# AdaLN block with a gated state scan and top-4 expert FFN

A Trainium2 kernel in Tile, and a series of changes to it. Each change is traced through the code, then its result is given.

The input holds 8 sequences of 512 tokens with 128 channels, cut into 16 chunks of 16 token pairs; chunk c owns schedule slots from `s0` = 16c on. Each function is entered in `todo` by `at` under a key of slot and order, and the loop over `sorted(todo)` calls the keys in rising order and each key's list in the order of entry, so projections of later chunks and the expert FFN of earlier ones share slots with the scan. For pair n of the scan, TensorE opens a PSUM bank of tag `S` for two pairs with `head` times `U`, adds `same` times `pr`, and VectorE in `s_odd` reads the bank, writes the new state into its last columns, and `s_out` copies the bank to SBUF. Buffers rotate by tag: three slots for `L` and for `pr`, two banks for `S`, one bank for `misc`. The waits between engines follow from the reads and writes in the order in which the code makes them.

## The inputs

The reference program's inputs, by name, type and shape:

~~~text
L0_attn_x: float32 [8, 512, 128]
L0_attn_norm_w: float32 [128]
L0_attn_W_v: float32 [128, 128]
L0_attn_W_a: float32 [2176, 128]
L0_attn_W_out: float32 [128, 128]
L0_ffn_router_weight: float32 [8, 128]
L0_ffn_router_bias: float32 [8]
L0_ffn_gate_up_proj: float32 [8, 512, 128]
L0_ffn_gate_up_proj_bias: float32 [8, 512]
L0_ffn_down_proj: float32 [8, 128, 256]
L0_ffn_down_proj_bias: float32 [8, 128]
L0_c: float32 [8, 128]
L0_wmod: float32 [128, 768]
~~~

## The kernel

This version passes the check below.

~~~python
import math
from contextlib import ExitStack
import concourse.bass as bass
import concourse.tile as tile
from concourse import mybir
from concourse.masks import make_identity
from concourse._compat import with_exitstack
F32 = mybir.dt.float32
AF = mybir.ActivationFunctionType
ALU = mybir.AluOpType
AX = mybir.AxisListType
P = 128
EPS = 1e-5
ALPHA = 1.702
LIMIT = 7.0
TOP_K = 4
SILU_MAX = ALPHA * LIMIT / (1.0 + math.exp(-ALPHA * LIMIT))
@with_exitstack
def adaln_block_kernel(
    ctx: ExitStack,
    tc: tile.TileContext,
    x: bass.AP,
    norm_w: bass.AP,
    wa_t: bass.AP,
    wv_t: bass.AP,
    wo_t: bass.AP,
    rw_t: bass.AP,
    r_bias: bass.AP,
    gu_t: bass.AP,
    gu_bias: bass.AP,
    dn_t: bass.AP,
    dn_bias: bass.AP,
    c_in: bass.AP,
    w_mod: bass.AP,
    out: bass.AP,
):
    nc = tc.nc
    B, T, D = x.shape
    H, M = 8, 16
    J = M + 1
    E = rw_t.shape[1]
    I = dn_t.shape[1]
    IC = I // P
    TQ = P // B
    NCH = T // (2 * TQ)
    CW = 2 * P
    NP = NCH * TQ
    NS = NCH // 2
    NW = 2 * CW
    GP = 2
    GW = GP * B
    NG = TQ // GP
    const = ctx.enter_context(tc.tile_pool(name="const", bufs=1))
    xs_p = ctx.enter_context(tc.tile_pool(name="xs", bufs=9))
    tok = ctx.enter_context(tc.tile_pool(name="tok", bufs=2))
    lg_p = ctx.enter_context(tc.tile_pool(name="lg", bufs=3))
    et_p = ctx.enter_context(tc.tile_pool(name="et", bufs=2))
    scan_p = ctx.enter_context(tc.tile_pool(name="scan", bufs=2))
    ffn_p = ctx.enter_context(tc.tile_pool(name="ffn", bufs=2))
    small = ctx.enter_context(tc.tile_pool(name="small", bufs=2))
    dram = ctx.enter_context(tc.tile_pool(name="dram", bufs=2, space=bass.MemoryType.DRAM))
    PS = bass.MemoryType.PSUM
    ps_s = ctx.enter_context(tc.tile_pool(name="ps_s", bufs=2, space=PS))
    ps_mm = ctx.enter_context(tc.tile_pool(name="ps_mm", bufs=2, space=PS))
    ps_gt = ctx.enter_context(tc.tile_pool(name="ps_gt", bufs=2, space=PS))
    ps_dn = ctx.enter_context(tc.tile_pool(name="ps_dn", bufs=1, space=PS))
    ps_misc = ctx.enter_context(tc.tile_pool(name="ps_misc", bufs=1, space=PS))
    def misc_psum(name):
        return ps_misc.tile([P, 512], F32, tag="misc", name=name)
    c_sb = const.tile([B, D], F32, name="c_sb")
    nc.sync.dma_start(c_sb, c_in)
    wmod_sb = ffn_p.tile([P, 6 * D], F32, tag="wB", name="wmod_sb", bufs=1)
    nc.scalar.dma_start(wmod_sb, w_mod)
    xs = {}
    def load_x(c):
        xs[c] = xs_p.tile([P, 2, D], F32, tag="x", name=f"x{c}")
        src = x.rearrange("b (c q k) d -> c k q b d", q=TQ, k=2)
        for k in range(2):
            nc.sync.dma_start(xs[c][:, k, :], src[c, k])
    load_x(0)
    load_x(1)
    nw_sb = const.tile([P, 1], F32, name="nw_sb")
    nc.sync.dma_start(nw_sb, norm_w)
    wav = const.tile([P, (J + 1) * P], F32, name="wav")
    wa_raw = lg_p.tile([P, P, J], F32, tag="L", name="wa_raw")
    nc.scalar.dma_start(wa_raw[:, : P // 2, :], wa_t[:, : P // 2 * J])
    nc.scalar.dma_start(wa_raw[:, P // 2 :, :], wa_t[:, P // 2 * J :])
    nc.scalar.dma_start(wav[:, J * P :], wv_t)
    load_x(2)
    wo_sb = const.tile([P, D], F32, name="wo_sb")
    nc.sync.dma_start(wo_sb, wo_t)
    rw_sb = const.tile([P, E], F32, name="rw_sb")
    nc.scalar.dma_start(rw_sb, rw_t)
    rb_sb = const.tile([P, E], F32, name="rb_sb")
    nc.scalar.dma_start(rb_sb, r_bias.to_broadcast([P, E]))
    gub_sb = const.tile([P, E, 2 * IC], F32, name="gub_sb")
    nc.scalar.dma_start(gub_sb, gu_bias.rearrange("p (e j) -> p e j", e=E))
    dnb_sb = const.tile([E, D], F32, name="dnb_sb")
    nc.scalar.dma_start(dnb_sb, dn_bias)
    gu_sb = const.tile([P, E, 2 * I], F32, name="gu_sb")
    nc.scalar.dma_start(gu_sb, gu_t.rearrange("p (e j) -> p e j", e=E))
    dn_sb = const.tile([P, E * IC, D], F32, name="dn_sb")
    nc.scalar.dma_start(dn_sb, dn_t.rearrange("e (ic p) d -> p (e ic) d", p=P))
    ident = const.tile([P, P], F32, name="ident")
    make_identity(nc, ident)
    same = const.tile([P, P], F32, name="same")
    nc.gpsimd.memset(same, 1.0)
    same3 = same.rearrange("p (h k) -> p h k", k=M)
    nc.gpsimd.affine_select(
        out=same3, in_=same3, compare_op=ALU.is_ge, fill=0.0, base=0,
        pattern=[[-M, H], [0, M]], channel_multiplier=1,
    )
    nc.gpsimd.affine_select(
        out=same3, in_=same3, compare_op=ALU.is_ge, fill=0.0, base=M - 1,
        pattern=[[M, H], [0, M]], channel_multiplier=-1,
    )
    head = const.tile([H, P], F32, name="head")
    nc.gpsimd.memset(head, 1.0)
    head3 = head.rearrange("p (h k) -> p h k", k=M)
    nc.gpsimd.affine_select(
        out=head3, in_=head3, compare_op=ALU.is_equal, fill=0.0, base=0,
        pattern=[[-1, H], [0, M]], channel_multiplier=1,
    )
    state0 = const.tile([P, B], F32, name="state0")
    nc.gpsimd.memset(state0, 0.0)
    mhalf = const.tile([P, 2], F32, name="mhalf")
    nc.gpsimd.memset(mhalf, -0.5)
    lower = const.tile([P, E, E], F32, name="lower")
    nc.gpsimd.memset(lower, 1.0)
    nc.gpsimd.affine_select(
        out=lower, in_=lower, compare_op=ALU.is_gt, fill=0.0, base=0,
        pattern=[[1, E], [-1, E]], channel_multiplier=0,
    )
    mod = const.tile([P, 6, D], F32, name="mod")
    def modulation():
        sil = small.tile([B, D], F32, tag="sil", name="sil", bufs=1)
        nc.scalar.activation(sil, c_sb, AF.Silu)
        psil = misc_psum("psil")
        nc.tensor.transpose(psil[:, :B], sil, ident[:B, :B])
        silT = tok.tile([P, TQ, B], F32, tag="hn", name="silT")
        nc.vector.tensor_copy(silT, psil[:, :B].unsqueeze(1).to_broadcast([P, TQ, B]))
        for half in range(2):
            pmod = misc_psum(f"pmod{half}")
            nc.tensor.matmul(
                pmod[:, : 3 * D],
                silT.rearrange("p t b -> p (t b)"),
                wmod_sb[:, half * 3 * D : (half + 1) * 3 * D],
                start=True, stop=True,
            )
            m3 = mod[:, 3 * half : 3 * half + 3, :]
            nc.scalar.copy(m3.rearrange("p a d -> p (a d)"), pmod[:, : 3 * D])
            nc.vector.tensor_scalar(m3[:, 1, :], m3[:, 1, :], 1.0, None, ALU.add)
            sgn = tok.tile([P, D], F32, tag="sgn", name=f"sgn{half}", bufs=1)
            nc.vector.tensor_scalar(sgn, m3[:, 2, :], 0.0, 2.0, ALU.is_ge, ALU.mult)
            mag = tok.tile([P, D], F32, tag="mag", name=f"mag{half}", bufs=1)
            nc.vector.scalar_tensor_tensor(mag, m3[:, 2, :], -1.0, m3[:, 2, :], ALU.mult, ALU.max)
            nc.vector.tensor_scalar(mag, mag, 0.25, None, ALU.max)
            nc.vector.scalar_tensor_tensor(m3[:, 2, :], sgn, -1.0, mag, ALU.add, ALU.mult)
    def gate_weights(i):
        cols = slice(i * P // 2, (i + 1) * P // 2)
        nc.vector.tensor_copy(
            wav[:, : J * P].rearrange("p (j c) -> p j c", c=P)[:, :, cols],
            wa_raw[:, cols, :].rearrange("p c j -> p j c"),
        )
    ub1_sb = const.tile([P, E, IC], F32, name="ub1_sb")
    gb_sb = const.tile([P, E, IC], F32, name="gb_sb")
    def biases():
        nc.vector.tensor_scalar(ub1_sb, gub_sb[:, :, IC:], 1.0, None, ALU.add)
        nc.vector.tensor_scalar(gb_sb, gub_sb[:, :, :IC], ALPHA, None, ALU.mult)
    def mod_row(i):
        return mod[:, i, :].unsqueeze(1).to_broadcast([P, 2, D])
    todo = {}
    def at(slot, fn, *args, o=5):
        todo.setdefault((slot, o), []).append((fn, args))
    def ln_stats(d, src, tag):
        d["mv"] = small.tile([P, 2, 2], F32, tag="mv" + tag, name="mv" + tag)
        for k in range(2):
            st = small.tile([P, 6], F32, tag="st" + tag, name="st" + tag)
            nc.vector.bn_stats(st, src[:, k, :])
            nc.vector.bn_aggr(d["mv"][:, k, :], st)
        rs = small.tile([P, 2], F32, tag="rs" + tag, name="rs" + tag)
        nc.gpsimd.tensor_scalar(rs, d["mv"][:, :, 1], EPS, None, ALU.add)
        nc.gpsimd.tensor_tensor(rs, rs, mhalf, ALU.pow)
        d["rs"] = rs
    def ln_apply(d, dst, src, tag):
        nm = small.tile([P, 2], F32, tag="nm" + tag, name="nm" + tag)
        nc.vector.scalar_tensor_tensor(
            nm, d["mv"][:, :, 0], -1.0, d["rs"], ALU.mult, ALU.mult
        )
        for k in range(2):
            nc.scalar.activation(
                dst[:, k, :], src[:, k, :], AF.Identity,
                bias=nm[:, k : k + 1], scale=d["rs"][:, k : k + 1],
            )
    def ln_mod(dst, scale_i, shift_i):
        nc.gpsimd.tensor_tensor(dst, dst, mod_row(scale_i), ALU.mult)
        nc.gpsimd.tensor_tensor(dst, dst, mod_row(shift_i), ALU.add)
    G = {}
    def g_ln(c):
        G[c] = g = {}
        ln_stats(g, xs[c], "a")
    def g_h(c):
        g = G[c]
        g["h"] = tok.tile([P, 2, D], F32, tag="h", name=f"h{c}")
        ln_apply(g, g["h"], xs[c], "a")
    def g_mod(c):
        ln_mod(G[c]["h"], 1, 0)
    def g_sq(c):
        g = G[c]
        ms = small.tile([P, 2], F32, tag="ms", name=f"ms{c}")
        for k in range(2):
            sq = tok.tile([P, D], F32, tag="sq", name=f"sq{c}_{k}", bufs=1)
            nc.scalar.activation(sq, g["h"][:, k, :], AF.Square, accum_out=ms[:, k : k + 1])
        rr = small.tile([P, 2], F32, tag="rr", name=f"rr{c}")
        nc.gpsimd.tensor_scalar(rr, ms, 1.0 / D, EPS, ALU.mult, ALU.add)
        nc.gpsimd.tensor_tensor(rr, rr, mhalf, ALU.pow)
        g["rr"] = rr
    def g_hn(c):
        g = G[c]
        g["hn"] = tok.tile([P, 2, D], F32, tag="hn", name=f"hn{c}")
        for k in range(2):
            nc.scalar.activation(
                g["hn"][:, k, :], g["h"][:, k, :], AF.Copy, scale=g["rr"][:, k : k + 1]
            )
    def g_tr(c):
        g = G[c]
        ph = misc_psum(f"ph{c}")
        for k in range(2):
            nc.tensor.transpose(ph[:, k * P : (k + 1) * P], g["hn"][:, k, :], ident)
        g["hnT"] = tok.tile([P, CW], F32, tag="hnT", name=f"hnT{c}")
        nc.scalar.activation(g["hnT"], ph[:, :CW], AF.Copy, scale=nw_sb)
    def g_xg(c):
        g = G[c]
        nc.gpsimd.tensor_tensor(g["h"], g["h"], mod_row(2), ALU.mult)
        nc.gpsimd.tensor_tensor(xs[c], xs[c], g["h"], ALU.add)
    def g_mm(c, b):
        g = G[c]
        if b == 0:
            g["L"] = lg_p.tile([P, J + 1, CW], F32, tag="L", name=f"L{c}")
        pg = ps_mm.tile([P, 2, CW], F32, tag="mm", name=f"pg{c}_{b}")
        for jj in range(2):
            j = 2 * b + jj
            nc.tensor.matmul(
                pg[:, jj, :], wav[:, j * P : (j + 1) * P], g["hnT"], start=True, stop=True
            )
        nc.scalar.copy(g["L"][:, 2 * b : 2 * b + 2, :], pg)
    def half(p, i=None, n=1):
        w = P // n
        return slice(p * P + (i or 0) * w, p * P + ((i or 0) + 1) * w if i is not None else (p + 1) * P)
    def g_max(c, p, i):
        g = G[c]
        if p == 0 and i == 0:
            g["mx"] = tok.tile([P, CW], F32, tag="mx", name=f"mx{c}")
        cols = half(p, i, 2)
        nc.vector.tensor_reduce(
            g["mx"][:, cols], g["L"][:, :J, cols].rearrange("p j t -> p t j"), AX.X, ALU.max
        )
    JP = [(0, 9), (9, J)]
    def g_sub(c, p, i):
        g = G[c]
        j0, j1 = JP[i]
        e = g["L"][:, j0:j1, half(p)]
        nc.gpsimd.tensor_tensor(
            e, e, g["mx"][:, half(p)].unsqueeze(1).to_broadcast([P, j1 - j0, P]), ALU.subtract
        )
    def g_exp(c, p):
        e = G[c]["L"][:, :J, half(p)]
        nc.scalar.activation(e, e, AF.Exp)
    def g_sum(c, p, i):
        g = G[c]
        if p == 0 and i == 0:
            g["z"] = tok.tile([P, CW], F32, tag="z", name=f"z{c}")
        cols = half(p, i, 2)
        nc.vector.tensor_reduce(
            g["z"][:, cols], g["L"][:, :J, cols].rearrange("p j t -> p t j"), AX.X, ALU.add
        )
    def g_rec(c, p):
        z = G[c]["z"][:, half(p)]
        nc.vector.reciprocal(z, z)
    def g_norm(c, p, i):
        g = G[c]
        j0, j1 = JP[i]
        e = g["L"][:, j0:j1, half(p)]
        nc.gpsimd.tensor_tensor(
            e, e, g["z"][:, half(p)].unsqueeze(1).to_broadcast([P, j1 - j0, P]), ALU.mult
        )
        if i == 0:
            u = g["L"][:, 0, half(p)]
            nc.gpsimd.tensor_tensor(u, u, g["L"][:, J, half(p)], ALU.mult)
    def g_et(c, i0, n):
        g = G[c]
        if i0 == 0:
            g["U"] = et_p.tile([H, M, P], F32, tag="U", name=f"U{c}")
            nc.sync.dma_start(g["U"], g["L"][:, 0, half(0)])
            g["ET"] = et_p.tile([P, M, P], F32, tag="ET", name=f"ET{c}")
        for i in range(i0, i0 + n):
            nc.sync.dma_start(g["ET"][:, i, :], g["L"][i :: M, 1:J, half(0)])
    S = {}
    SV = {}
    state = {"s": state0}
    PR = {}
    def s_u(gr):
        c, r = divmod(gr, NG)
        S[gr] = ps_s.tile([P, (M + 1) * GW], F32, tag="S", name=f"S{gr}")
        nc.tensor.matmul(
            S[gr][:, : M * GW].rearrange("p (i w) -> p i w", w=GW),
            head, G[c]["U"][:, :, r * GW : (r + 1) * GW], start=True, stop=False,
            skip_group_check=True,
        )
    def s_even(n):
        c, q = divmod(n, TQ)
        pr = scan_p.tile([P, M, B], F32, tag="pr", name=f"pr{n}", bufs=3)
        nc.vector.tensor_tensor(
            pr, G[c]["ET"][:, :, q * B : (q + 1) * B],
            state["s"].unsqueeze(1).to_broadcast([P, M, B]), ALU.mult,
        )
        sl = n % GP
        nc.tensor.matmul(
            S[n // GP][:, : M * GW].rearrange("p (i w) -> p i w", w=GW)[:, :, sl * B : (sl + 1) * B],
            same, pr, start=False, stop=True, skip_group_check=True,
        )
    def s_odd(n):
        c, q = divmod(n, TQ)
        sl = n % GP
        bank = S[n // GP]
        sm = bank[:, : M * GW].rearrange("p (i w) -> p i w", w=GW)[:, :, sl * B : (sl + 1) * B]
        ed = G[c]["L"][:, :J, P + q * B : P + (q + 1) * B]
        nc.vector.tensor_tensor(ed[:, 1:, :], ed[:, 1:, :], sm, ALU.mult)
        s2 = bank[:, M * GW + sl * B : M * GW + (sl + 1) * B]
        nc.vector.tensor_reduce(s2, ed.rearrange("p j b -> p b j"), AX.X, ALU.add)
        state["s"] = s2
    HG = NG // 2
    def s_out(gr):
        hc, r = divmod(gr, HG)
        if r == 0:
            SV[hc] = scan_p.tile([P, M + 1, HG * GW], F32, tag="SV", name=f"SV{hc}")
        nc.scalar.copy(
            SV[hc][:, :, r * GW : (r + 1) * GW],
            S.pop(gr).rearrange("p (i w) -> p i w", w=GW),
        )
    A = {}
    def a_y(c, hf):
        if hf == 0:
            A[c] = {
                "yP": scan_p.tile([P, P], F32, tag="yP", name=f"yP{c}"),
                "yD": scan_p.tile([P, P], F32, tag="yD", name=f"yD{c}"),
            }
        sv = SV.pop(2 * c + hf)
        cols = slice(hf * P // 2, (hf + 1) * P // 2)
        nc.sync.dma_start(A[c]["yP"][:, cols], sv[::M, :M, :])
        nc.gpsimd.tensor_copy(A[c]["yD"][:, cols], sv[:, M, :])
    def a_mm(c):
        a = A[c]
        a["po"] = misc_psum(f"po{c}")
        for k, y in enumerate((a["yP"], a["yD"])):
            nc.tensor.matmul(
                a["po"][:, k * P : (k + 1) * P], y, wo_sb,
                start=True, stop=True,
            )
    def a_x1(c):
        a = A[c]
        t = tok.tile([P, 2, D], F32, tag="t", name=f"t{c}", bufs=1)
        nc.vector.tensor_tensor(
            t, a["po"][:, :CW].rearrange("p (k d) -> p k d", d=D), mod_row(2), ALU.mult
        )
        nc.gpsimd.tensor_tensor(xs[c], xs[c], t, ALU.add)
    def a_ln(c):
        ln_stats(A[c], xs[c], "b")
    def a_h(c):
        A[c]["h"] = tok.tile([P, 2, D], F32, tag="h2", name=f"h2_{c}", bufs=1)
        ln_apply(A[c], A[c]["h"], xs[c], "b")
    def a_mod(c):
        ln_mod(A[c]["h"], 4, 3)
    F = {}
    def a_tr(c):
        s, r = divmod(c, 2)
        ph = misc_psum(f"ph2_{c}")
        for k in range(2):
            nc.tensor.transpose(ph[:, k * P : (k + 1) * P], A[c]["h"][:, k, :], ident)
        if r == 0:
            F[s] = {"h2T": ffn_p.tile([P, NW], F32, tag="h2T", name=f"h2T{s}")}
        nc.scalar.copy(F[s]["h2T"][:, r * CW : (r + 1) * CW], ph[:, :CW])
    KT = NW // P
    def r_lg(s):
        f = F[s]
        pr = misc_psum(f"pr{s}")
        for k in range(KT):
            nc.tensor.matmul(
                pr[:, k * E : (k + 1) * E], f["h2T"][:, k * P : (k + 1) * P], rw_sb,
                start=True, stop=True,
            )
        f["lg"] = lg = small.tile([P, KT, E], F32, tag="lg", name=f"lg{s}")
        nc.vector.tensor_tensor(
            lg, pr[:, : KT * E].rearrange("p (k e) -> p k e", e=E),
            rb_sb.unsqueeze(1).to_broadcast([P, KT, E]), ALU.add,
        )
        lmx = small.tile([P, KT], F32, tag="lmx", name=f"lmx{s}")
        nc.vector.tensor_reduce(lmx, lg, AX.X, ALU.max)
        f["le"] = le = small.tile([P, KT, E], F32, tag="le", name=f"le{s}")
        nc.vector.tensor_tensor(
            le, lg, lmx.unsqueeze(2).to_broadcast([P, KT, E]), ALU.subtract
        )
    def r_exp(s):
        le = F[s]["le"]
        nc.scalar.activation(le, le, AF.Exp)
    def r_rank(s):
        f = F[s]
        other = f["lg"].unsqueeze(2).to_broadcast([P, KT, E, E])
        mine = f["lg"].unsqueeze(3).to_broadcast([P, KT, E, E])
        gt = small.tile([P, KT, E, E], F32, tag="gt", name=f"gt{s}", bufs=1)
        nc.vector.tensor_tensor(gt, other, mine, ALU.is_gt)
        eq = small.tile([P, KT, E, E], F32, tag="eq", name=f"eq{s}", bufs=1)
        nc.vector.tensor_tensor(eq, other, mine, ALU.is_equal)
        eqf = eq.rearrange("p k e f -> p k (e f)")
        nc.gpsimd.tensor_tensor(
            eqf, eqf,
            lower.rearrange("p e f -> p (e f)").unsqueeze(1).to_broadcast([P, KT, E * E]),
            ALU.mult,
        )
        nc.gpsimd.tensor_tensor(gt, gt, eq, ALU.add)
        f["gt"] = gt
    def r_comb(s):
        f = F[s]
        rank = small.tile([P, KT, E], F32, tag="rank", name=f"rank{s}")
        nc.vector.tensor_reduce(rank, f["gt"], AX.X, ALU.add)
        comb = small.tile([P, KT, E], F32, tag="comb", name=f"comb{s}")
        nc.vector.scalar_tensor_tensor(comb, rank, float(TOP_K), f["le"], ALU.is_lt, ALU.mult)
        cs = small.tile([P, KT], F32, tag="cs", name=f"cs{s}")
        nc.vector.tensor_reduce(cs, comb, AX.X, ALU.add)
        nc.vector.reciprocal(cs, cs)
        nc.vector.tensor_tensor(
            comb, comb, cs.unsqueeze(2).to_broadcast([P, KT, E]), ALU.mult
        )
        f["comb"] = comb
    def r_bc(s):
        f = F[s]
        pc = misc_psum(f"pc{s}")
        for k in range(KT):
            nc.tensor.transpose(pc[:E, k * P : (k + 1) * P], f["comb"][:, k, :], ident)
        f["cT"] = small.tile([E, NW], F32, tag="cT", name=f"cT{s}")
        nc.scalar.copy(f["cT"], pc[:E, :])
        cA = ffn_p.tile([P, NW], F32, tag="w", name=f"cA{s}")
        nc.scalar.mul(cA[:E, :], pc[:E, :], 1.0 / ALPHA)
        f["cD"] = dram.tile([E, NW], F32, tag="cD", name=f"cD{s}")
        nc.sync.dma_start(f["cD"], cA[:E, :])
    def r_wb(s, e0, n):
        f = F[s]
        if e0 == 0:
            f["wB"] = ffn_p.tile([P, E, NW], F32, tag="wB", name=f"wB{s}", bufs=1)
        src = f["cD"][e0 : e0 + n].rearrange("e n -> (e n)").unsqueeze(0)
        nc.sync.dma_start(f["wB"][:, e0 : e0 + n, :], src.to_broadcast([P, n * NW]))
    def e_front(s, u):
        e, ic = divmod(u, IC)
        f = F[s]
        pup = ps_mm.tile([P, NW], F32, tag="mm", name=f"pup{s}_{u}")
        nc.tensor.matmul(
            pup, gu_sb[:, e, I + ic * P : I + (ic + 1) * P], f["h2T"], start=True, stop=True
        )
        up = ffn_p.tile([P, NW], F32, tag="up", name=f"up{s}_{u}", bufs=5)
        nc.scalar.activation(up, pup, AF.Identity, bias=ub1_sb[:, e, ic : ic + 1])
        nc.gpsimd.tensor_scalar(up, up, 1.0 + LIMIT, 1.0 - LIMIT, ALU.min, ALU.max)
        f["up", u] = up
    def e_gate(s, u):
        e, ic = divmod(u, IC)
        f = F[s]
        pgt = ps_gt.tile([P, NW], F32, tag="gt", name=f"pgt{s}_{u}")
        nc.tensor.matmul(
            pgt, gu_sb[:, e, ic * P : (ic + 1) * P], f["h2T"], start=True, stop=True
        )
        nc.scalar.activation(pgt, pgt, AF.Silu, bias=gb_sb[:, e, ic : ic + 1], scale=ALPHA)
        f["gt", u] = pgt
    def e_act(s, u):
        f = F[s]
        up = f["up", u]
        nc.vector.scalar_tensor_tensor(up, f.pop(("gt", u)), SILU_MAX, up, ALU.min, ALU.mult)
    def e_down(s, e):
        f = F[s]
        pd = ps_dn.tile([P, NW], F32, tag="pd", name=f"pd{s}_{e}")
        for ic in range(IC):
            nc.tensor.matmul(
                pd, dn_sb[:, e * IC + ic, :], f.pop(("up", e * IC + ic)),
                start=(ic == 0), stop=(ic == IC - 1),
            )
        f["pd", e] = pd
    def e_comb(s, e):
        f = F[s]
        pd = f.pop(("pd", e))
        if e == 0:
            f["yT"] = ffn_p.tile([P, NW], F32, tag="yT", name=f"yT{s}")
            nc.vector.tensor_tensor(f["yT"], pd, f["wB"][:, e, :], ALU.mult)
            return
        w = ffn_p.tile([P, NW], F32, tag="w", name=f"w{s}_{e}")
        nc.vector.tensor_tensor(w, pd, f["wB"][:, e, :], ALU.mult)
        nc.gpsimd.tensor_tensor(f["yT"], f["yT"], w, ALU.add)
    def e_out(s, r):
        f = F[s]
        c = 2 * s + r
        pb = misc_psum(f"pb{c}")
        for k in range(2):
            blk = slice((2 * r + k) * P, (2 * r + k + 1) * P)
            o = pb[:, k * P : (k + 1) * P]
            nc.tensor.matmul(o, f["yT"][:, blk], ident, start=True, stop=False)
            nc.tensor.matmul(o, f["cT"][:, blk], dnb_sb, start=False, stop=True)
        t = tok.tile([P, 2, D], F32, tag="y", name=f"y{c}", bufs=1)
        nc.vector.tensor_tensor(
            t, pb[:, :CW].rearrange("p (k d) -> p k d", d=D), mod_row(5), ALU.mult
        )
        nc.gpsimd.tensor_tensor(t, t, xs[c], ALU.add)
        dst = out.rearrange("b (c q k) d -> c k q b d", q=TQ, k=2)
        for k in range(2):
            nc.sync.dma_start(dst[c, k], t[:, k, :])
    for n in range(-1, NP):
        if n >= 0:
            at(n, s_odd, n, o=0)
        if n + 1 < NP:
            at(n, s_even, n + 1, o=1)
    for gr in range(NP // GP):
        at(gr * GP - 2, s_u, gr, o=0 if gr == 0 else 2)
        at(gr * GP + GP, s_out, gr, o=2)
    at(-60, modulation)
    at(-39, gate_weights, 0)
    at(-39, gate_weights, 1)
    at(-30, biases)
    for c in range(NCH):
        s0 = c * TQ
        if c >= 3:
            at(s0 - 48, load_x, c)
        at(s0 - 44, g_ln, c)
        at(s0 - 43, g_h, c)
        at(s0 - 42, g_mod, c)
        at(s0 - 41, g_sq, c)
        at(s0 - 40, g_hn, c)
        at(s0 - 39, g_tr, c)
        at(s0 - 38, g_xg, c)
        for b in range((J + 1) // 2):
            at(s0 - 32 + b * 12 // 9, g_mm, c, b)
        for p in range(2):
            for i in range(2):
                at(s0 - 20 + 2 * p + i, g_max, c, p, i)
                at(s0 - 18 + 2 * p + i, g_sub, c, p, i)
                at(s0 - 14 + 3 * p + i, g_sum, c, p, i)
                at(s0 - 11 + 3 * p + i, g_norm, c, p, i)
            at(s0 - 15, g_exp, c, p)
            at(s0 - 12 + 3 * p, g_rec, c, p)
        for r in range(4):
            at(s0 - 9 + r, g_et, c, 4 * r, 4)
        e0 = s0 + TQ
        at(s0 + TQ // 2 + 1, a_y, c, 0, o=3)
        at(e0 + 1, a_y, c, 1, o=3)
        at(e0 + 3, a_mm, c)
        at(e0 + 3, a_x1, c)
        at(e0 + 4, a_ln, c)
        at(e0 + 5, a_h, c)
        at(e0 + 5, a_mod, c)
        at(e0 + 6, a_tr, c)
    for s in range(NS):
        e0 = (2 * s + 2) * TQ
        at(e0 + 7, r_lg, s)
        at(e0 + 8, r_exp, s)
        at(e0 + 8, r_rank, s)
        at(e0 + 9, r_comb, s)
        at(e0 + 10, r_bc, s)
        for k in range(4):
            at(e0 + 11 + k, r_wb, s, 2 * k, 2)
        for u in range(E * IC):
            at(e0 + 7 + 2 * u, e_front, s, u)
            at(e0 + 8 + 2 * u, e_gate, s, u)
            at(e0 + 9 + 2 * u, e_act, s, u)
        for e in range(E):
            at(e0 + 12 + 4 * e, e_down, s, e)
            at(e0 + 14 + 4 * e, e_comb, s, e)
        at(e0 + 44, e_out, s, 0)
        at(e0 + 45, e_out, s, 1)
    with tc.manual_schedule():
        for key in sorted(todo):
            for fn, args in todo[key]:
                fn(*args)
def kernel(**inputs):
    import numpy as np
    import concourse.bacc as bacc
    from concourse.bass_utils import run_bass_kernel_spmd
    a = {n: np.asarray(v) for n, v in inputs.items()}
    E, I2, D = a["L0_ffn_gate_up_proj"].shape
    laid = {
        "x": a["L0_attn_x"],
        "norm_w": a["L0_attn_norm_w"].reshape(D, 1),
        "wa_t": a["L0_attn_W_a"].T,
        "wv_t": a["L0_attn_W_v"].T,
        "wo_t": a["L0_attn_W_out"].T,
        "rw_t": a["L0_ffn_router_weight"].T,
        "r_bias": a["L0_ffn_router_bias"].reshape(1, E),
        "gu_t": a["L0_ffn_gate_up_proj"].transpose(2, 0, 1).reshape(D, E * I2),
        "gu_bias": a["L0_ffn_gate_up_proj_bias"].reshape(E * I2 // 128, 128).T,
        "dn_t": a["L0_ffn_down_proj"].transpose(0, 2, 1),
        "dn_bias": a["L0_ffn_down_proj_bias"],
        "c": a["L0_c"],
        "w_mod": a["L0_wmod"],
    }
    nc = bacc.Bacc("TRN2", target_bir_lowering=False, num_devices=1)
    arrays, args = {}, []
    for name, v in laid.items():
        v = np.ascontiguousarray(v)
        arrays[f"in_{name}_dram"] = v
        args.append(
            nc.dram_tensor(f"in_{name}_dram", v.shape, mybir.dt.from_np(v.dtype), kind="ExternalInput").ap()
        )
    args.append(
        nc.dram_tensor("out_0_dram", laid["x"].shape, F32, kind="ExternalOutput").ap()
    )
    with tile.TileContext(nc) as tc:
        adaln_block_kernel(tc, *args)
    r = run_bass_kernel_spmd(nc, [arrays], core_ids=[0])
    return r.results[0]["out_0_dram"]
~~~

## The check

Each version is built for the chip and then run in the instruction-level simulator with its race detector on. The run must end, and the outputs must be finite and agree with the reference within bounds. A version can fail by a data race (a PSUM bank conflict among them), a semaphore race, a deadlock, NaN or inf, wrong values, a read of memory that it has not written, or a refusal by the build. The simulator fills memory that was never written with NaN and refuses most reads of bytes that still belong to an earlier tile. Tile gives a tile its slot at its first write; tiles of one tag take their slots in the order in which the code first writes them, while other ready work may be reordered; a deadlock over slots is found when the kernel is built.

## Change 1, to the kernel above

~~~diff
--- before.py
+++ after.py
@@ -82,9 +82,7 @@
     nw_sb = const.tile([P, 1], F32, name="nw_sb")
     nc.sync.dma_start(nw_sb, norm_w)
     wav = const.tile([P, (J + 1) * P], F32, name="wav")
-    wa_raw = lg_p.tile([P, P, J], F32, tag="L", name="wa_raw")
-    nc.scalar.dma_start(wa_raw[:, : P // 2, :], wa_t[:, : P // 2 * J])
-    nc.scalar.dma_start(wa_raw[:, P // 2 :, :], wa_t[:, P // 2 * J :])
+    nc.scalar.dma_start(wav[:, : J * P], wa_t)
     nc.scalar.dma_start(wav[:, J * P :], wv_t)
     load_x(2)
     wo_sb = const.tile([P, D], F32, name="wo_sb")
@@ -156,12 +154,6 @@
             nc.vector.scalar_tensor_tensor(mag, m3[:, 2, :], -1.0, m3[:, 2, :], ALU.mult, ALU.max)
             nc.vector.tensor_scalar(mag, mag, 0.25, None, ALU.max)
             nc.vector.scalar_tensor_tensor(m3[:, 2, :], sgn, -1.0, mag, ALU.add, ALU.mult)
-    def gate_weights(i):
-        cols = slice(i * P // 2, (i + 1) * P // 2)
-        nc.vector.tensor_copy(
-            wav[:, : J * P].rearrange("p (j c) -> p j c", c=P)[:, :, cols],
-            wa_raw[:, cols, :].rearrange("p c j -> p j c"),
-        )
     ub1_sb = const.tile([P, E, IC], F32, name="ub1_sb")
     gb_sb = const.tile([P, E, IC], F32, name="gb_sb")
     def biases():
@@ -518,8 +510,6 @@
         at(gr * GP - 2, s_u, gr, o=0 if gr == 0 else 2)
         at(gr * GP + GP, s_out, gr, o=2)
     at(-60, modulation)
-    at(-39, gate_weights, 0)
-    at(-39, gate_weights, 1)
     at(-30, biases)
     for c in range(NCH):
         s0 = c * TQ
@@ -584,7 +574,7 @@
     laid = {
         "x": a["L0_attn_x"],
         "norm_w": a["L0_attn_norm_w"].reshape(D, 1),
-        "wa_t": a["L0_attn_W_a"].T,
+        "wa_t": a["L0_attn_W_a"].reshape(D, 17, D).transpose(2, 1, 0).reshape(D, 17 * D),
         "wv_t": a["L0_attn_W_v"].T,
         "wo_t": a["L0_attn_W_out"].T,
         "rw_t": a["L0_ffn_router_weight"].T,
~~~

The change reorders the columns of `W_a.T` on the host and loads them by one DMA straight into `wav`, dropping `wa_raw` and `gate_weights`. Two things are to be checked: whether the host's column order matches the `wav[:, j * P : (j + 1) * P]` slices that `g_mm` reads, and whether the `L` tiles still get their slots in order without `wa_raw` as the tag's first tile.

`W_a.reshape(D, 17, D)` makes row 17c + j into element `[c, j]`, and `transpose(2, 1, 0)` with the last reshape puts it into column 128j + c. The removed `gate_weights` took `wa_raw[:, c, j]`, which was column 17c + j of `W_a.T`, to column 128j + c of `wav`. The DMA into `wav[:, : J * P]` moves 17 * 128 = 2,176 columns already in that order, and `wv_t` fills columns 2,176 to 2,303. `g_mm` for `b` = 0 to 8 slices j = 0 to 17, so each slice up to j = 16 holds one gate over 128 channels and slice 17 holds `wv_t`, and each matmul depends on the DMA that wrote its slice.

Tag `L` has three slots, sized by the `[P, J + 1, CW]` tile. `L` of chunk c is first written by `g_mm` at slot 16c - 32, and its last accessor is `s_odd` at slot 16c + 15. The tile three chunks on is first written at slot 16(c + 3) - 32 = 16c + 16, after that accessor, so every wait for a slot ends.

Verdict: it passes the check.

Result: the version passed the check.

## Change 2, on top of change 1

~~~diff
--- before.py
+++ after.py
@@ -82,7 +82,9 @@
     nw_sb = const.tile([P, 1], F32, name="nw_sb")
     nc.sync.dma_start(nw_sb, norm_w)
     wav = const.tile([P, (J + 1) * P], F32, name="wav")
-    nc.scalar.dma_start(wav[:, : J * P], wa_t)
+    wa_raw = lg_p.tile([P, P, J], F32, tag="L", name="wa_raw")
+    nc.scalar.dma_start(wa_raw[:, : P // 2, :], wa_t[:, : P // 2 * J])
+    nc.scalar.dma_start(wa_raw[:, P // 2 :, :], wa_t[:, P // 2 * J :])
     nc.scalar.dma_start(wav[:, J * P :], wv_t)
     load_x(2)
     wo_sb = const.tile([P, D], F32, name="wo_sb")
~~~

The change replaces the single DMA into `wav[:, : J * P]` with a `wa_raw` tile of tag `L`, filled by two DMAs. Two things are to be checked: whether the `L` slot of `wa_raw` is released in time for the `g_mm` tiles of that tag, and whether every column of `wav` that `g_mm` reads has been written before the first matmul.

`wa_raw` is first written by its two DMAs, ahead of every `g_mm`, so it takes one of the three slots of tag `L`. The version it starts from has no `gate_weights`, so the two DMAs are its only accessors and its release depends on them alone. `L0` and `L1` take the other slots at schedule slots -32 and -16, and `L2`, first written at slot 0, can take the one that `wa_raw` gives up. The rotation of the tag is closed.

`wav` has 18 * 128 = 2,304 columns. The line that writes it is now `nc.scalar.dma_start(wav[:, J * P :], wv_t)`, which fills columns 2,176 to 2,303. Columns 0 to 2,175 belonged to the DMA that the diff takes out; the weights go to `wa_raw` and stay there.

`g_mm(0, 0)` at slot -32 uses `wav[:, j * P : (j + 1) * P]` with j = 0, columns 0 to 127, as the operand of its first matmul. That matmul reads SBUF that was never written; a chip would take whatever lay there as gate weights.

Verdict: it reads memory that it has not written, or goes out of bounds.

Result: the version read memory that it had not written, or went out of bounds.

~~~text
RuntimeError: Attempt to read data for sbuf tensor wav_108 (id: 11) accessed memory that's uninitialized
~~~

## Change 3, to the kernel above

~~~diff
--- before.py
+++ after.py
@@ -314,10 +314,12 @@
             pr, G[c]["ET"][:, :, q * B : (q + 1) * B],
             state["s"].unsqueeze(1).to_broadcast([P, M, B]), ALU.mult,
         )
+        PR[n] = pr
+    def s_sum(n):
         sl = n % GP
         nc.tensor.matmul(
             S[n // GP][:, : M * GW].rearrange("p (i w) -> p i w", w=GW)[:, :, sl * B : (sl + 1) * B],
-            same, pr, start=False, stop=True, skip_group_check=True,
+            same, PR.pop(n), start=False, stop=True, skip_group_check=True,
         )
     def s_odd(n):
         c, q = divmod(n, TQ)
@@ -514,8 +516,9 @@
             at(n, s_odd, n, o=0)
         if n + 1 < NP:
             at(n, s_even, n + 1, o=1)
+            at(n, s_sum, n + 1, o=9)
     for gr in range(NP // GP):
-        at(gr * GP - 2, s_u, gr, o=0 if gr == 0 else 2)
+        at(gr * GP - 1, s_u, gr, o=0 if gr == 0 else 6)
         at(gr * GP + GP, s_out, gr, o=2)
     at(-60, modulation)
     at(-39, gate_weights, 0)
@@ -536,14 +539,14 @@
             at(s0 - 32 + b * 12 // 9, g_mm, c, b)
         for p in range(2):
             for i in range(2):
-                at(s0 - 20 + 2 * p + i, g_max, c, p, i)
-                at(s0 - 18 + 2 * p + i, g_sub, c, p, i)
-                at(s0 - 14 + 3 * p + i, g_sum, c, p, i)
-                at(s0 - 11 + 3 * p + i, g_norm, c, p, i)
-            at(s0 - 15, g_exp, c, p)
-            at(s0 - 12 + 3 * p, g_rec, c, p)
+                at(s0 - 21 + 4 * p + 2 * i, g_max, c, p, i)
+                at(s0 - 18 + 4 * p + i, g_sub, c, p, i)
+                at(s0 - 12 + 4 * p + 2 * i, g_sum, c, p, i)
+                at(s0 - 8 + 4 * p + i, g_norm, c, p, i)
+            at(s0 - 13, g_exp, c, p)
+            at(s0 - 9 + 4 * p, g_rec, c, p)
         for r in range(4):
-            at(s0 - 9 + r, g_et, c, 4 * r, 4)
+            at(s0 - 7 + r, g_et, c, 4 * r, 4)
         e0 = s0 + TQ
         at(s0 + TQ // 2 + 1, a_y, c, 0, o=3)
         at(e0 + 1, a_y, c, 1, o=3)
~~~

The change moves the matmul of `s_even` into a later `s_sum`, issues `s_u` one slot later, and respaces the softmax steps and `g_et`. Two things are to be checked: whether `s_u` still opens each `S` bank before the first `s_sum` adds to it, and whether each softmax step, through `g_norm` and `g_et`, still follows the step whose result it reads.

Group gr covers pairs 2gr and 2gr + 1. `s_u(gr)` has key (2gr - 1, 6), or (-1, 0) for the first group; `s_sum(2gr)` has (2gr - 1, 9) and `s_sum(2gr + 1)` has (2gr, 9). All three are matmuls into one bank, and the Trainium skill, page "TensorE: Matmul & The Clock Gate", states that matmuls start and complete in program order. The `start=True` matmul therefore opens the bank for both pairs before either sum, and `s_odd(n)` at (n, 0) follows `s_sum(n)` at (n - 1, 9).

Relative to `s0`, `g_mm` ends at -22. For p = 0, `g_max` stands at -21 and -19, `g_sub` at -18 and -17, `g_exp` at -13, `g_sum` at -12 and -10, `g_rec` at -9, `g_norm` at -8 and -7. For p = 1 they are -17 and -15, -14 and -13, -13, -8 and -6, -5, -4 and -3. At -13, `g_sub(c, 1, 1)` is entered before `g_exp(c, 1)`; at -7, `g_norm(c, 0, 1)` before the first `g_et`. `g_et` ends at -4, and `s_even` begins at -1.

Verdict: it passes the check.

Result: the version passed the check.

## Change 4, on top of change 3

~~~diff
--- before.py
+++ after.py
@@ -518,7 +518,7 @@
             at(n, s_even, n + 1, o=1)
             at(n, s_sum, n + 1, o=9)
     for gr in range(NP // GP):
-        at(gr * GP - 1, s_u, gr, o=0 if gr == 0 else 6)
+        at(gr * GP - 2, s_u, gr, o=0 if gr == 0 else 2)
         at(gr * GP + GP, s_out, gr, o=2)
     at(-60, modulation)
     at(-39, gate_weights, 0)
~~~

The change issues `s_u` one slot earlier, at `gr * GP - 2`, while `s_sum` stays at order 9. Two things are to be checked: whether `s_out` of group `gr - 2` precedes the write by which `s_u` takes that group's `ps_s` slot, and whether `g_et` has issued the load of `U` before the first `s_u` of each chunk reads it.

`s_out(gr - 2)` is entered at slot (gr - 2) * 2 + 2 = 2gr - 2, order 2, and `s_u(gr)` now has the same key. `at` appends to one list per key; the loop over `gr` enters `s_out(gr - 2)` two iterations before `s_u(gr)`, so it is called first. Tag `S` has two slots, so `S[gr]` takes the one of `S[gr - 2]`. The other late reader of that bank is `s_even(2gr - 2)`, whose `state["s"]` lies in it, and its key is (2gr - 3, 1). Every accessor precedes the write that needs the slot.

The first group of chunk c is gr = 8c, so its `s_u` stands at slot 16c - 2. `g_norm(c, 0, 0)` finishes the `u` row at 16c - 8, and `g_et(c, 0, 4)` issues the load of `U` at 16c - 7. The matmul reads `G[c]["U"]`, so it waits for that DMA to land.

`s_sum(2gr)` at (2gr - 1, 9) then adds to an opened bank, and `s_odd(2gr)` at (2gr, 0) reads it.

Verdict: it passes the check.

Result: the version passed the check.

## Change 5, to the kernel above

~~~diff
--- before.py
+++ after.py
@@ -584,7 +584,7 @@
     laid = {
         "x": a["L0_attn_x"],
         "norm_w": a["L0_attn_norm_w"].reshape(D, 1),
-        "wa_t": a["L0_attn_W_a"].T,
+        "wa_t": a["L0_attn_W_a"].reshape(D, 17, D).transpose(2, 1, 0).reshape(D, 17 * D),
         "wv_t": a["L0_attn_W_v"].T,
         "wo_t": a["L0_attn_W_out"].T,
         "rw_t": a["L0_ffn_router_weight"].T,
~~~

The change lays out `wa_t` on the host with the gate index outside the channel index and leaves the kernel body as it was. Two things are to be checked: whether the `[P, P, J]` view of `wa_raw` that `gate_weights` rearranges agrees with the new column order, and whether the two half DMAs together still cover all of `wa_t`.

Host column 128j + c now holds gate j of channel c. The DMAs fill `wa_raw` flat, so `wa_raw[:, a, b]` receives host column 17a + b. `gate_weights` copies it to column 128b + a of `wav`, and `g_mm` uses that column as gate b of channel a. The two orders agree where 17a + b = 128b + a, that is 16a = 127b, which within the ranges holds for a = b = 0 and for a = 127, b = 16. The other 2,174 columns are misplaced: column 128 of `wav`, read as gate 1 of channel 0, holds host column 1, gate 0 of channel 1.

`P // 2 * J` is 1,088, so the two DMAs move columns 0 to 1,087 and 1,088 to 2,175, which is all of `wa_t`. The two `gate_weights` calls cover a = 0 to 63 and 64 to 127, so every column of `wav[:, : J * P]` is written.

The data is complete and in the wrong places. The softmax over j for one channel therefore mixes logits of other channels and gates, and the scan runs to a finite but wrong output.

Verdict: it gives wrong values.

Result: the version gave wrong values.

~~~text
output 0 (8, 512, 128): relative error 1.280e+00 (under 2e-2 is asked for); farthest at (0, 66, 97): -23.612014770507812 for 5.240009784698486
~~~

## Change 6, on top of change 4

~~~diff
--- before.py
+++ after.py
@@ -314,12 +314,10 @@
             pr, G[c]["ET"][:, :, q * B : (q + 1) * B],
             state["s"].unsqueeze(1).to_broadcast([P, M, B]), ALU.mult,
         )
-        PR[n] = pr
-    def s_sum(n):
         sl = n % GP
         nc.tensor.matmul(
             S[n // GP][:, : M * GW].rearrange("p (i w) -> p i w", w=GW)[:, :, sl * B : (sl + 1) * B],
-            same, PR.pop(n), start=False, stop=True, skip_group_check=True,
+            same, pr, start=False, stop=True, skip_group_check=True,
         )
     def s_odd(n):
         c, q = divmod(n, TQ)
@@ -516,7 +514,6 @@
             at(n, s_odd, n, o=0)
         if n + 1 < NP:
             at(n, s_even, n + 1, o=1)
-            at(n, s_sum, n + 1, o=9)
     for gr in range(NP // GP):
         at(gr * GP - 2, s_u, gr, o=0 if gr == 0 else 2)
         at(gr * GP + GP, s_out, gr, o=2)
~~~

The change puts the `same` matmul back into `s_even` and removes `s_sum` with its schedule entry. Two things are to be checked: whether the `start=True` matmul of `s_u` is issued before the first `s_even` of its group accumulates into the same `S` bank, and whether the respaced `g_norm` and `g_et` still write `ET` before `s_even` reads it.

`s_u(gr)` has key (2gr - 2, 2), or (-2, 0) for the first group. `s_even(2gr)` has (2gr - 1, 1) and `s_even(2gr + 1)` has (2gr, 1), so the `start=True` matmul is issued before both `start=False` ones. The Trainium skill, page "PSUM — Partial Sum Buffer", states that such a later matmul adds where an element's bit is set. `s_u` sets the bits on columns 0 to 255, which the two sums write between them, and `s2` goes by VectorE to columns from 256 on, which leaves the bits alone. `s_odd(2gr)` at (2gr, 0) reads after the first sum.

Relative to `s0`, p = 0 has `g_sum` at -12 and -10, `g_rec` at -9 and `g_norm` at -8 and -7. `g_et` runs at -7 to -4, four rows of `ET` per call, 16 in all. At -7 `g_norm(c, 0, 1)` was entered in the list before `g_et(c, 0, 4)`. The first `s_even` of the chunk stands at -1 and waits for the loads, because it reads `ET`.

Verdict: it passes the check.

Result: the version passed the check.

## Change 7, to the kernel above

~~~diff
--- before.py
+++ after.py
@@ -314,10 +314,12 @@
             pr, G[c]["ET"][:, :, q * B : (q + 1) * B],
             state["s"].unsqueeze(1).to_broadcast([P, M, B]), ALU.mult,
         )
+        PR[n] = pr
+    def s_sum(n):
         sl = n % GP
         nc.tensor.matmul(
             S[n // GP][:, : M * GW].rearrange("p (i w) -> p i w", w=GW)[:, :, sl * B : (sl + 1) * B],
-            same, pr, start=False, stop=True, skip_group_check=True,
+            same, PR.pop(n), start=False, stop=True, skip_group_check=True,
         )
     def s_odd(n):
         c, q = divmod(n, TQ)
@@ -514,8 +516,9 @@
             at(n, s_odd, n, o=0)
         if n + 1 < NP:
             at(n, s_even, n + 1, o=1)
+            at(n, s_sum, n + 1, o=9)
     for gr in range(NP // GP):
-        at(gr * GP - 2, s_u, gr, o=0 if gr == 0 else 2)
+        at(gr * GP - 1, s_u, gr, o=0 if gr == 0 else 6)
         at(gr * GP + GP, s_out, gr, o=2)
     at(-60, modulation)
     at(-39, gate_weights, 0)
~~~

The change moves the matmul of `s_even` into `s_sum` at order 9 and issues `s_u` at `gr * GP - 1`, order 6 after the first group. Two things are to be checked: whether each `s_u` precedes every `s_sum` that accumulates into its `S` bank, and whether each `s_sum` takes its `pr` from `PR` before that tile's slot is reused.

`s_u(gr)` is entered at (2gr - 1, 6), and at (-1, 0) for gr = 0. The sums into its bank are `s_sum(2gr)` at (2gr - 1, 9) and `s_sum(2gr + 1)` at (2gr, 9). Order 6 and order 0 both sort before order 9 of the same slot, and the Trainium skill, page "TensorE: Matmul & The Clock Gate", keeps matmuls in program order, so the `start=True` write comes first. The bank is free by then: `s_out(gr - 2)` has key (2gr - 2, 2). `s_odd(n)` at (n, 0) reads after `s_sum(n)` at (n - 1, 9).

`s_even(n)` at (n - 1, 1) writes `pr` and sets `PR[n]`; `s_sum(n)` at (n - 1, 9) pops the same entry, so `PR` holds one tile at a time. Tag `pr` has `bufs=3`. The tile that reuses the slot of pair n is that of pair n + 3, first written at (n + 2, 1), three slots after the matmul that reads pair n. That matmul is the last accessor, so the release it gates always comes.

Verdict: it passes the check.

Result: the version passed the check.

## Change 8, on top of change 7

~~~diff
--- before.py
+++ after.py
@@ -518,7 +518,7 @@
             at(n, s_even, n + 1, o=1)
             at(n, s_sum, n + 1, o=9)
     for gr in range(NP // GP):
-        at(gr * GP - 1, s_u, gr, o=0 if gr == 0 else 6)
+        at(gr * GP - 2, s_u, gr, o=0 if gr == 0 else 2)
         at(gr * GP + GP, s_out, gr, o=2)
     at(-60, modulation)
     at(-39, gate_weights, 0)
~~~

The change returns `s_u` to slot `gr * GP - 2`, order 2 after the first group, with `s_sum` still split from `s_even`. Two things are to be checked: whether the `ps_s` slot that `s_u` writes has had its last reads, by `s_out` and `s_even`, issued beforehand, and whether `s_sum` at order 9 still precedes the `s_odd` that reads its columns.

The bank of `S[gr - 2]` serves pairs 2gr - 4 and 2gr - 3. `s_odd(2gr - 3)` writes `s2` into it at (2gr - 3, 0), `s_even(2gr - 2)` reads that `s2` as `state["s"]` at (2gr - 3, 1), and `s_out(gr - 2)` copies the bank at (2gr - 2, 2). `s_u(gr)` now shares this last key. Entries of one key are called in the order of entry, and iteration gr - 2 of the loop entered `s_out` before iteration gr entered `s_u`. Both reads are therefore issued before the first write of `S[gr]`, which waits for their release.

`s_sum(n)` has key (n - 1, 9) and `s_odd(n)` has key (n, 0), the start of the next slot. `s_odd(n)` reads the columns that `s_sum(n)` wrote, so VectorE waits for that matmul. The opening write is earlier still: (2gr - 2, 2) against (2gr - 1, 9) for the first sum. `s_sum(2gr + 1)` at (2gr, 9) adds to the other 8 columns of each 16, after `s_odd(2gr)` has been issued, and keeps the bank's first pair intact.

Verdict: it passes the check.

Result: the version passed the check.
